# Layer 0 schedule: adjacency tile builds and the splitting of x into two-part rows spread over more steps, with per-block waits on the dense row loads

A Trainium2 kernel in raw Bass, reviewed for correctness before it was run.

## The reference

~~~python
import numpy as np
import jax
import jax.numpy as jnp
def _softmax(x, axis=-1):
    return jax.nn.softmax(x, axis=axis)
def _gelu(x):
    return jax.nn.gelu(x, approximate=True)
def _silu(x):
    return jax.nn.silu(x)
def _sigmoid(x):
    return jax.nn.sigmoid(x)
def _layernorm(x, axis=-1, eps=1e-05):
    m = jnp.mean(x, axis=axis, keepdims=True)
    v = jnp.var(x, axis=axis, keepdims=True)
    return (x - m) / jnp.sqrt(v + eps)
def _scatter_add(tgt, idx, src, axis=0):
    return tgt.at[idx].add(src)
def _segment_sum(src, seg, n):
    return jax.ops.segment_sum(src, seg, n)
kernel_name = 'mk_gnn_resnorm_d2_gnn_r16_9d10c2'
def setup_inputs(seed: int=0):
    np.random.seed(seed)
    _w = jnp.asarray
    def _rec_inputs():
        import jax
        import jax.numpy as jnp
        _gk = jax.random.key(seed)
        x = -0.0002117 + 1 * jax.random.normal(jax.random.fold_in(_gk, 1), (6250, 256), jnp.float32)
        _s = jax.random.randint(jax.random.fold_in(_gk, 2), (50000,), 0, 6250, jnp.int32)
        _d = jax.random.randint(jax.random.fold_in(_gk, 3), (50000,), 0, 6250, jnp.int32)
        _loop = jnp.arange(6250, dtype=jnp.int32)
        src = jnp.concatenate([_s, _d, _loop])
        dst = jnp.concatenate([_d, _s, _loop])
        _o = jnp.argsort(dst, stable=True)
        src = src[_o]
        dst = dst[_o]
        return (x, src, dst)
    x, src, dst = _rec_inputs()
    def _L0_gnn_setup():
        import jax, jax.numpy as jnp
        import numpy as np
        N_NODES = 6250
        N_EDGES = 20000
        D_IN, D_HID, D_OUT = (256, 1024, 256)
        BN_EPS = 1e-05
        key = jax.random.key(seed)
        ks = jax.random.split(key, 6)
        x = jax.random.normal(ks[0], (N_NODES, D_IN), dtype=jnp.float32)
        edge_index = jax.random.randint(ks[1], (2, N_EDGES), 0, N_NODES, dtype=jnp.int64)
        W1 = jax.random.normal(ks[2], (D_IN, D_HID), dtype=jnp.float32) * (1.0 / np.sqrt(D_IN))
        b1 = jnp.zeros((D_HID,), dtype=jnp.float32)
        gamma = jnp.ones((D_HID,), dtype=jnp.float32)
        beta = jnp.zeros((D_HID,), dtype=jnp.float32)
        W2 = jax.random.normal(ks[3], (D_HID, D_OUT), dtype=jnp.float32) * (1.0 / np.sqrt(D_HID))
        b2 = jnp.zeros((D_OUT,), dtype=jnp.float32)
        return {'x': x, 'edge_index': edge_index, 'W1': W1, 'b1': b1, 'gamma': gamma, 'beta': beta, 'W2': W2, 'b2': b2}
    _L0_gnn_all = _L0_gnn_setup()
    _L0_gnn_in = {k: v for k, v in _L0_gnn_all.items() if k in ('W1', 'b1', 'gamma', 'beta', 'W2', 'b2')}
    del _L0_gnn_all
    def _L1_gnn_setup():
        import jax, jax.numpy as jnp
        import numpy as np
        N, E, D, H = (625, 20000, 256, 256)
        key = jax.random.key(seed)
        ks = jax.random.split(key, 8)
        s = 1.0 / np.sqrt(D)
        return {'x': jax.random.normal(ks[0], (N, D), jnp.float32), 'edge_index': jax.random.randint(ks[1], (2, E), 0, N, dtype=jnp.int32), 'W1': jax.random.normal(ks[2], (H, D), jnp.float32) * s, 'b1': jnp.zeros((H,), jnp.float32), 'W2': jax.random.normal(ks[3], (H, H), jnp.float32) * s, 'b2': jnp.zeros((H,), jnp.float32), 'W3': jax.random.normal(ks[4], (H, H), jnp.float32) * s, 'b3': jnp.zeros((H,), jnp.float32)}
    _L1_gnn_all = _L1_gnn_setup()
    _L1_gnn_in = {k: v for k, v in _L1_gnn_all.items() if k in ('W1', 'b1', 'W2', 'b2', 'W3', 'b3')}
    del _L1_gnn_all
    return {'x': x, 'src': src, 'dst': dst, 'L0_gnn_W1': _L0_gnn_in['W1'], 'L0_gnn_b1': _L0_gnn_in['b1'], 'L0_gnn_gamma': _L0_gnn_in['gamma'], 'L0_gnn_beta': _L0_gnn_in['beta'], 'L0_gnn_W2': _L0_gnn_in['W2'], 'L0_gnn_b2': _L0_gnn_in['b2'], 'L1_gnn_W1': _L1_gnn_in['W1'], 'L1_gnn_b1': _L1_gnn_in['b1'], 'L1_gnn_W2': _L1_gnn_in['W2'], 'L1_gnn_b2': _L1_gnn_in['b2'], 'L1_gnn_W3': _L1_gnn_in['W3'], 'L1_gnn_b3': _L1_gnn_in['b3']}
def reference(x, src, dst, L0_gnn_W1, L0_gnn_b1, L0_gnn_gamma, L0_gnn_beta, L0_gnn_W2, L0_gnn_b2, L1_gnn_W1, L1_gnn_b1, L1_gnn_W2, L1_gnn_b2, L1_gnn_W3, L1_gnn_b3):
    import jax
    import jax.numpy as jnp
    def _L0_gnn_ref(x, edge_index, W1, b1, gamma, beta, W2, b2):
        import jax, jax.numpy as jnp
        import numpy as np
        N_NODES = 6250
        N_EDGES = 20000
        D_IN, D_HID, D_OUT = (256, 1024, 256)
        BN_EPS = 1e-05
        src, dst = (edge_index[0], edge_index[1])
        agg = jax.ops.segment_sum(x[src], dst, num_segments=x.shape[0])
        h = agg + x
        h1 = h @ W1 + b1
        mean = jnp.mean(h1, axis=0)
        var = jnp.mean(jnp.square(h1 - mean), axis=0)
        h1 = (h1 - mean) * jax.lax.rsqrt(var + BN_EPS) * gamma + beta
        h1 = jax.nn.relu(h1)
        out = jax.nn.relu(h1 @ W2 + b2)
        return out
    def _L1_gnn_ref(x, edge_index, W1, b1, W2, b2, W3, b3):
        import jax, jax.numpy as jnp
        import numpy as np
        N, E, D, H = (625, 20000, 256, 256)
        n = x.shape[0]
        loop = jnp.arange(n, dtype=edge_index.dtype)
        src = jnp.concatenate([edge_index[0], loop])
        dst = jnp.concatenate([edge_index[1], loop])
        deg = jax.ops.segment_sum(jnp.ones_like(dst, jnp.float32), dst, num_segments=n)
        dinv = jnp.where(deg > 0, jax.lax.rsqrt(deg), 0.0)
        norm = dinv[src] * dinv[dst]
        def layer(h, W, b):
            h = h @ W.T
            msg = h[src] * norm[:, None]
            agg = jax.ops.segment_sum(msg, dst, num_segments=n)
            return jax.nn.relu(agg + b)
        h = layer(x, W1, b1)
        h = layer(h, W2, b2)
        h = layer(h, W3, b3)
        return h
    edge_index = jnp.stack([src, dst])
    x = _layernorm(x + _L0_gnn_ref(x, edge_index, L0_gnn_W1, L0_gnn_b1, L0_gnn_gamma, L0_gnn_beta, L0_gnn_W2, L0_gnn_b2), axis=-1)
    x = _layernorm(x + _L1_gnn_ref(x, edge_index, L1_gnn_W1, L1_gnn_b1, L1_gnn_W2, L1_gnn_b2, L1_gnn_W3, L1_gnn_b3), axis=-1)
    return x
_drawn_inputs = setup_inputs
def setup_inputs(seed=0):
    import zlib
    import numpy as np
    out = dict(_drawn_inputs(seed))
    spreads = {'L0_gnn_b1': (0.0, 0.8),
     'L0_gnn_gamma': (1.0, 0.2),
     'L0_gnn_beta': (0.0, 0.1),
     'L0_gnn_b2': (0.0, 0.1),
     'L1_gnn_b1': (0.0, 0.314),
     'L1_gnn_b2': (0.0, 0.1),
     'L1_gnn_b3': (0.0, 0.1)}
    factors = {}
    for name, (base, spread) in spreads.items():
        noise = np.random.default_rng([zlib.crc32(name.encode()), seed]).standard_normal(out[name].shape)
        drawn = base * np.exp(spread * noise) if base else spread * noise
        out[name] = jnp.asarray(drawn.astype(out[name].dtype))
    for name, factor in factors.items():
        out[name] = (out[name] * factor).astype(out[name].dtype)
    return out
~~~

## The kernel before

This version passed the check below.

Parts that the change does not touch are left out, as marked.

~~~python
import itertools
from contextlib import ExitStack
import concourse.bass as bass
from concourse import mybir
F32 = mybir.dt.float32
BF16 = mybir.dt.bfloat16
F32R = mybir.dt.float32r
FP16 = mybir.dt.float16
I32 = mybir.dt.int32
U8 = mybir.dt.uint8
U16 = mybir.dt.uint16
U32 = mybir.dt.uint32
ALU = mybir.AluOpType
ACT = mybir.ActivationFunctionType
AX_X = mybir.AxisListType.X
P = 128
TILES = 8
SLOTS = 4
WIN = 128
CHUNK = 256
PAD_DST = 8192
EPS = 1e-5
MARGIN = 55
DENSE = ((0, 16), (28, 44), (56, 72), (82, 90))
HALF = -1
SUPER = 16
PAIR = 2
SPAN = 12
TALLY = 96
NARROW = 32
STRIPS = 4
HALVES = 1
EACH = TILES // (HALVES * STRIPS)
PITCH = NARROW // EACH
BLOCKS = 7
PAIRS = 4
HALVED = 2
UPPER = -4096
FRONT = 4
HALFRUNS = 4
QUAD = 4
SLOTS0 = 3
def gnn_kernel(nc, x, src, dst, w1, b1, gamma, beta, w2, b2, wl, bl, out):
    N, D = x.shape
    E = src.shape[0]
    HID = w1.shape[1]
    DH, HT = D // P, HID // P
    HP = HT // 2
    GE = TILES * P
    NG = -(-E // GE)
    TAIL = E - (NG - 1) * GE
    NWIN = -(-N // WIN)
    NCOL = max(N, NWIN * WIN) + WIN
    NB = -(-N // P)
    NCH = N // CHUNK
    REM = N - NCH * CHUNK
    BPC = CHUNK // P
    REMB = N - (NB - 1) * P
    HB = 8
    NHB = (NB - 1) // HB
    NROW = NHB + 1
    assert NG <= P and 0 < REM <= P and D == 2 * P and HT % 2 == 0 and NCH % 2 == 0
    assert N < PAD_DST - WIN and NB == NROW * BLOCKS and NB - 1 == NHB * HB
    ND = len(DENSE)
    DG = [g1 - g0 for g0, g1 in DENSE]
    DT = [n * TILES for n in DG]
    NSG = [-(-n // SUPER) for n in DT]
    G0, T0, S0 = ([sum(n[:d]) for d in range(ND + 1)] for n in (DG, DT, NSG))
    NT, NS, MSG = T0[ND], S0[ND], max(NSG)
    STEP = ND * NB
    assert all(g1 < NG for g0, g1 in DENSE) and 4 < NSG[0] and MSG <= 8
    SPARSE = [k for k in range(NG) if k == HALF or not any(g0 <= k < g1 for g0, g1 in DENSE)]
    NSP = len(SPARSE)
    NTP = G0[ND] * TILES
    assert SUPER == PAIR * TILES and NG % PAIR == 0
    assert all(g0 % PAIR == 0 and g1 % PAIR == 0 for g0, g1 in DENSE)
    EVERY = list(range(NG))
    DLOADS = NB // BLOCKS
    ENDS = [8, 20, 32, NSP - 8]
    BEGUN = [0, 7, 19, 19]
    CLOSING = {i: 2 for i in range(NSP - 7, NSP - 2)}
    LATER = range(1, 4)
    STEPS_AT = {a: [[] for _ in range(NSP)] for a in LATER}
    BETWEEN = {a: [] for a in LATER}
    for a in LATER:
# ... lines 86 to 90 left out
        for b in range(BEGUN[a]):
            if b < len(early):
                STEPS_AT[a - 1][early[b]].append((a, 0, b))
            else:
                BETWEEN[a].append((a, 0, b))
    def retire_plan(added, pairs):
        last = max(added)
        per = E / N
        ready = []
        for c in range(NCH + 1):
            lo, hi = c * CHUNK - MARGIN, (c + 1) * CHUNK + MARGIN
            ready.append((max(added[k] for k in range(NG) if k * GE < hi * per and (k + 1) * GE > lo * per), c))
        ready.sort()
        at, when = [[] for _ in range(last + 1)], 0
        for t, c in ready:
            when = max(t, when)
            when = min(when + (len(at[when]) > (when >= pairs)), last)
            at[when].append(c)
        return at
    def bounds(added, at):
        when = {c: t for t, cs in enumerate(at) for c in cs}
        least, most = [], []
        for k in range(NG):
            here = min(int((k + 0.5) * GE * N / E) // CHUNK, NCH)
            gone = [c for c in when if when[c] < added[k]]
            least.append(max([CHUNK * (c + 1) for c in gone if c < here], default=0))
            most.append(min([CHUNK * c for c in gone if c > here], default=PAD_DST))
            assert here not in gone
        return least, most
    RUNS0 = [divmod(j, 2) for j in range(HALFRUNS)]
    FIRST0 = [S0[d] + QUAD * q for d, q in RUNS0]
    assert all(NSG[d] == 2 * QUAD for d, q in RUNS0) and FIRST0 == list(range(0, QUAD * HALFRUNS, QUAD))
    TILES0 = QUAD * SUPER * HALFRUNS
    DGROUPS = [k for g0, g1 in DENSE for k in range(g0, g1)]
    LIGHT = DGROUPS[:TILES0 // TILES]
    HALFS = (DGROUPS[TILES0 // TILES] if TILES0 % TILES else None, HALF, HALF, HALF)
    assert TILES0 % TILES in (0, TILES // 2)
    SPARSE0 = [k for k in range(NG) if k not in LIGHT]
    NS0 = len(SPARSE0)
    def spread(things, s0, s1):
        at = [[] for _ in range(NS0)]
        for n, t in enumerate(things):
            at[s0 + n * (s1 - s0) // len(things)].append(t)
        return at
    BEGIN = 2
    TURN = NS0 // 2 if HALFRUNS else BEGIN
    TILES_AT = [a + b for a, b in zip(spread(range(TILES0), BEGIN, TURN), spread(range(TILES0, NT), TURN, NS0 - 1))]
    BUILT0 = [max(s for s in range(NS0) if t in TILES_AT[s]) for t in range(QUAD * SUPER - 1, TILES0, QUAD * SUPER)]
    READY0, END0 = (BUILT0[0] + 2 if HALFRUNS else 0), NS0 - 9
    WINDOW0 = [(READY0 + j * (END0 - READY0) // HALFRUNS, READY0 + (j + 1) * (END0 - READY0) // HALFRUNS)
               for j in range(HALFRUNS)]
    assert all(s0 >= b + 2 for (s0, s1), b in zip(WINDOW0, BUILT0))
    STEPS0 = [[] for _ in range(NS0)]
    for j, (s0, s1) in enumerate(WINDOW0):
        for s, steps in enumerate(spread(range(j * NB, (j + 1) * NB), s0, s1)):
            STEPS0[s] += steps
    NSTEP0 = HALFRUNS * NB
    added0 = [0] * NG
    for s, k in enumerate(SPARSE0):
        added0[k] = s
    for t in range(TILES0):
        k, j = DGROUPS[t // TILES], t // (QUAD * SUPER)
        added0[k] = max(added0[k], WINDOW0[j][1])
    added1 = [max([i for i, g in enumerate(SPARSE) if g == k] + [1 + ENDS[d] for d, (g0, g1) in enumerate(DENSE) if g0 <= k < g1])
              for k in range(NG)]
    assert max(added1) == NSP - 1
    AT0, AT1 = retire_plan(added0, NS0), retire_plan(added1, NSP - 4)
    assert max(added0) == NS0 - 1
    bound0, bound1 = bounds(added0, AT0), bounds(added1, AT1)
    LEAST = [max(a, b) for a, b in zip(bound0[0], bound1[0])]
    MOST = [min(a, b) for a, b in zip(bound0[1], bound1[1])]
    ORDER0 = [c for cs in AT0 for c in cs]
    ORDER1 = [c for cs in AT1 for c in cs]
    assert sorted(ORDER0) == sorted(ORDER1) == list(range(NCH + 1)) and ORDER0[-1] == NCH
    TURN0 = {c: r for r, c in enumerate(ORDER0)}
    FIRST = [T0[d] + g * SUPER for d in range(ND) for g in range(NSG[d])]
    LAST = [T0[d] + min(DT[d], (g + 1) * SUPER) - 1 for d in range(ND) for g in range(NSG[d])]
    assert sum(TILES_AT, []) == list(range(NT))
    READ = 5
    PARTS_AT = [list(range(3 * s - 3, min(3 * s, NCH + 1))) if HALFRUNS and s else [] for s in range(NS0)]
    assert not HALFRUNS or (sum(PARTS_AT, []) == list(range(NCH + 1)) and not any(PARTS_AT[READY0 - 1:]))
    PLAN, owed = [], []
    for s in range(NS0):
        steps = iter(STEPS0[s])
        def one_step():
            return [("dense", k, 0) for k in itertools.islice(steps, 1)]
        def hidden_products(cs):
            work = []
            for c in cs:
                if c != cs[0]:
                    work.append(("own", TURN0[c], 0))
                for pr in range(HP):
                    work += [("hidden", TURN0[c], pr)] + one_step()
            return work
        work = [("strips", s, 0)] + one_step() + hidden_products(owed)
        work += ([] if owed else one_step()) + [("sums", s, 0)] + [("own", TURN0[c], 0) for c in AT0[s][:1]]
        owed = AT0[s]
        work += [("dense", k, 0) for k in steps]
        if s == NS0 - 1:
            work += hidden_products(owed)
        more = [("tile", t, 0) for t in TILES_AT[s]]
        for n, c in enumerate(PARTS_AT[s]):
            more.insert((n + 1) * (len(more) + 1) // 4, ("part", c, 0))
        behind = [[] for _ in work]
        for n, m in enumerate(more):
            behind[(2 * n + 1) * len(work) // (2 * len(more))].append(m)
        PLAN.append([x for w, ms in zip(work, behind) for x in (w, *ms)])
    x1_d = nc.dram_tensor("x1_d", (N, D), F32).ap()
    tables = [nc.dram_tensor(f"table{i}_d", (N, D), F32).ap() for i in range(2)]
    parts = [nc.dram_tensor(f"parts{i}_d", (NB * P, HALVED * D), F32).ap() for i in range(2)]
    h_d = nc.dram_tensor("h_d", ((NCH + 1) * P, HT * CHUNK), F32).ap()
    NBP = NB + NB % 2
    ad_d = nc.dram_tensor("ad_d", (ND, P, MSG, NBP * P), U8).ap()
    assert (DLOADS - 1) * BLOCKS // 2 + PAIRS == NBP // 2 and BLOCKS < 2 * PAIRS
    src_d = nc.dram_tensor("src_d", (NG, GE), F32).ap()
    with ExitStack() as ctx:
        def sb(name, shape, dt=F32):
            return ctx.enter_context(nc.sbuf_tensor(name, shape, dt))
        def sem(name):
            return ctx.enter_context(nc.semaphore(name))
        ps = ctx.enter_context(nc.psum_tensor("ps", [P, 8, 512], F32))
        iota = sb("iota", [P, P])
        iotap = sb("iotap", [P, 1])
        ident = sb("ident", [P, P])
        ones = sb("ones", [P, 1])
        zeros = sb("zeros", [P, DH])
# ... lines 217 to 226 left out
        ctl = sb("ctl", [1, NG], I32)
        offs = sb("offs", [1, NT], I32)
        bases = sb("bases", [1, NS], I32)
        early = sb("early", [1, 1], I32)
        least = sb("least", [1, 2, NG])
        LIMIT = (P - 1, SPAN - 1, -1, 0, TALLY - 1, 0, -1)
        LIMITS = len(LIMIT)
# ... lines 234 to 236 left out
        with nc.sbuf_tensor("ring", [P, SLOTS, TILES, D], F32) as ring:
            split0 = ring[:, SLOTS0, :, :].rearrange("p t d -> p (t d)").rearrange(
                "p (u b e d) -> p u b e d", u=2, b=BPC, e=HALVED)
        sb("ringlow", [P, SLOTS0, TILES, D])
        hbuf0 = sb("hbuf0", [P, QUAD, HALVED * D], F32R)
        hot = sb("hot", [P, 2, TILES, NARROW])
        place = sb("place", [P, 2, HALVES, WIN])
# ... lines 244 to 255 left out
        bnbias = sb("bnbias", [P, HT])
        xs = sb("xs", [P, 2, BPC, D])
        with nc.sbuf_tensor("us", [P, 2, DH, CHUNK], F32) as us:
            xparts = us[:, :, :, :].rearrange("p u b d -> p (u b d)").rearrange("p (u b d) -> p u b d", u=2, b=BPC)
            turned = us[0:NG, :, :, :].rearrange("p u h n -> p (u h n)")
        wide0 = sb("wide0", [P, 2, QUAD, P], F32R)
        LEFT = WIN // 2
        TOOK = LEFT + 2 * WIN
# ... lines 264 to 268 left out
        gmin_i = turned[:, at + 9 + NB:at + 10 + NB].bitcast(I32)
        assert TALLY <= WIN and at + 10 + NB <= 2 * DH * CHUNK
        lnst = sb("lnst", [P, BPC, 6])
        lnmv = sb("lnmv", [P, BPC, 2])
        lnstd = sb("lnstd", [P, BPC])
        lnrec = sb("lnrec", [P, BPC])
        gcol = sb("gcol", [NG, 5 + 5 * TILES])
        pcur = sb("pcur", [P, 1])
# ... lines 277 to 281 left out
        TB = 4
        JW = NBP // 2 * SPAN
        SETUP = 4 * GE + HALVES * P
        BUILD = max(SETUP, 2 * NBP * P // 4 + TB * (P // 2) + TB * (JW // 2))
        VCOLS = max(BUILD + P // 2 + JW // 2 + 2 * P + 3 * NTP, (2 * HALVED + 7) * BPC * D)
# ... lines 287 to 298 left out
        u_at[0] = 0
        ts = part(vreg, 2 * BPC * D).rearrange("p (u b d) -> p u b d", u=2, b=BPC)
        x1s = part(vreg, 2 * BPC * D).rearrange("p (u b d) -> p u b d", u=2, b=BPC)
        split = part(vreg, 2 * BPC * HALVED * D).rearrange("p (u b e d) -> p u b e d", u=2, b=BPC, e=HALVED)
        ownrows = part(vreg, 2 * BPC * D).rearrange("p (u b d) -> p u b d", u=2, b=BPC)
        yt = part(vreg, BPC * D).rearrange("p (b d) -> p b d", b=BPC)
        assert u_at[0] <= VCOLS
        rel_f, lo_f, key_f, hi_f = (vreg[0:NG, i * GE:(i + 1) * GE] for i in range(4))
        mask_f = us[0:NG, :, :, :].rearrange("p s h n -> p (s h n)")
        DEGC = -(-NCOL // 8) * 8
        ACOLS = MSG * 2 * PAIRS * P // 4
        BCOLS = BLOCKS * HALVED * D
        KCOLS = DEGC + DH * HID + HT * (NCH + 1) * 6
        UCOLS = max(KCOLS + 2 * HT * CHUNK, 2 * ACOLS + BCOLS + 2 * MSG * P)
        u_at[0] = 0
        with nc.sbuf_tensor("ureg", [P, UCOLS], F32) as ureg:
# ... lines 315 to 323 left out
        wide = sb("wide", [P, 2, MSG, P], F32R)
        assert ACOLS + BCOLS + 2 * MSG * P <= KCOLS
        abuf.append(sb("abuf1", [P, MSG, 2 * PAIRS * P], U8))
        with nc.sbuf_tensor("hbuf1", [P, BLOCKS, HALVED * D], F32R) as hbuf1:
            hbufs = (hbuf, hbuf1)
        sb("between", [P, KCOLS + HT * CHUNK - (2 * ACOLS + BCOLS + 2 * MSG * P)])
        quads = sb("quads", [P, 2, QUAD, 2 * PAIRS * P], U8)
        assert 2 * QUAD * 2 * PAIRS * P <= 4 * HT * CHUNK
        RAW = 3 * DH * D
        wraw = [acc[:, 1, NCOL - RAW + i * DH * D:NCOL - RAW + (i + 1) * DH * D].rearrange("p (h d) -> p h d", h=DH)
# ... lines 334 to 338 left out
        GS = TILES * D
# ... lines 340 to 343 left out
        tabx = flat[:, 3 * GS:4 * GS].rearrange("p (b d) -> p b d", b=HB)
        assert HB * D == GS
        s_const = sem("s_const")
        s_edge = [sem(f"s_edge{i}") for i in range(2)]
# ... lines 348 to 357 left out
        s_kc = sem("s_kc")
        s_pad = sem("s_pad")
        s_wtp = sem("s_wtp")
        s_wtc = sem("s_wtc")
# ... lines 362 to 382 left out
        s_partl = [sem(f"s_partl{i}") for i in range(2)]
        s_partst = [sem(f"s_partst{i}") for i in range(2)]
        s_quad = [sem(f"s_quad{i}") for i in range(2)]
        s_row = [sem(f"s_row{i}") for i in range(QUAD)]
        s_wide0 = sem("s_wide0")
        s_step0 = sem("s_step0")
        s_dacc0 = sem("s_dacc0")
        aggs = [{
# ... lines 391 to 393 left out
            "kept": sem(f"s_kept{a}"),
            "sum": sem(f"s_sum{a}"),
            "acc": sem(f"s_acc{a}"),
        } for a in range(4)]
# ... lines 398 to 411 left out
        mlps = {"relu": sem("s_relu"), "y": sem("s_ym"), "v": sem("s_vm"), "std": sem("s_stdm"),
                "xl": [sem(f"s_xlm_{i}") for i in range(2)], "st": [sem(f"s_stm_{i}") for i in range(2)],
                "tb": [sem(f"s_tbm_{i}") for i in range(2)], "tbzero": (0, 0),
                "zero": 0, "vzero": 0, "stzero": (0, 0), "xzero": (0, 0), "lnzero": 0}
        gx = {k: sem(f"s_x{k}") for k in ("src", "tab", "oh", "gm", "rows", "hot", "sum", "acc", "go")}
        NCH1 = NCH + 1
        SPOT, TURNS = END0 + 1, 19
        STATS_AT = list(range(NS0 - 2 - HT, NS0 - 2))
        WELL = len(sum(AT0[:STATS_AT[0]], []))
        EVEN, ODD = NCH // 2 + 1, NCH // 2
        STEPS = [9, 3, 3, 6]
        ADDED, NORMED = 2, 4
        STORES = [32, 16, 16, 16]
        WIDE = REM // 16 * 16
        slow_sems = retiring("x", True, True)
        slow = []
        for a in range(4):
            s = dict(slow_sems)
            before = max(a - 1, 0)
            s["zero"] = a * NCH1
            s["xzero"] = (a * EVEN, a * ODD)
            s["vzero"] = sum(STEPS[1:a]) * NCH1
            s["stzero"] = tuple(sum(STORES[1:a]) * n for n in (EVEN, ODD))
            s["tbzero"] = tuple(16 * before * n for n in (EVEN, ODD))
            s["yzero"] = before * NCH1
# ... lines 437 to 441 left out
        for a in range(1, 4):
# ... lines 443 to 447 left out
            s["xzero"] = ((a - 1) * EVEN, (a - 1) * ODD)
            s["vzero"] = sum(STEPS[1:a]) * NCH1
            s["stzero"] = tuple(sum(STORES[1:a]) * n for n in (EVEN, ODD))
            s["tbzero"] = tuple(16 * (a - 1) * n for n in (EVEN, ODD))
        assert ORDER1.index(NCH) >= NCH - 1
        block = ctx.enter_context(nc.Block())
        def blocks_stored(eng, n):
            for u in range(2):
                if len(range(u, n, 2)):
                    eng.wait_ge(s_bst[u], 16 * len(range(u, n, 2)))
        def wait(eng, s, n):
            if not isinstance(n, int) or n > 0:
                eng.wait_ge(s, n)
        def order(eng, s, begun=0):
# ... lines 462 to 467 left out
        KEYS = 15
# ... lines 469 to 475 left out
        def blocks(n):
            return [(b, min(P, n - b * P)) for b in range(-(-n // P))]
        def rows_of(t, c):
            v = t[cols(c), :]
# ... lines 480 to 486 left out
        MORDER = ORDER0[:-3:-1] + sorted(ORDER0[:-2])
        MLOAD = 12
        def step_of(a, d, b):
            return ((a - 1) * ND + d) * NB + b
        def rows_loaded(a, u, e):
            fed = a * STEP + sum(CLOSING.values())
            loads = 2 + (fed + BLOCKS - ((BLOCKS if e else FRONT))) // BLOCKS
            return 16 * len(range(u, loads, 2))
        def stored(eng, s, per):
            eng.wait_ge(s["st"][0], s["stzero"][0] + per * EVEN)
# ... lines 497 to 502 left out
        SOURCE = (x, tables[0], tables[1], tables[0])
        OWNBANK = (1, 0, 0, 0)
        BUILDBANK = 2
# ... lines 506 to 512 left out
        def rows_landed(a, i):
            groups, slots = (SPARSE, SLOTS) if a else (SPARSE0, SLOTS0)
            return 16 * sum(len(gathered(a, groups[n])) for n in range(i % slots, i + 1, slots))
        def load_edges(eng, t, e, landed):
            most, at = (NG - 1) // 16 * 16, (NG - 1) * GE
# ... lines 518 to 533 left out
        def store_tile(eng, s, to, buf, u, c, landed):
            if c < NCH or "rem" not in s:
                eng.dma_start(rows_of(to, c), tile_of(buf, u, c)).then_inc(landed, 16)
                return
# ... lines 538 to 547 left out
                return
            if a == 0:
                eng.wait_ge(s["v"], v + r * K + K - 2)
            else:
                eng.wait_ge(s["ra"], s["razero"] + r + 1)
            store_tile(eng, s, tables[a % 2], ts, u, c, s["tb"][u])
            eng.wait_ge(s["v"], v + r * K + K)
            halved = split[:, u, :, :, :].rearrange("p b e d -> p b (e d)")
            eng.dma_start(rows_of(parts[a % 2], c), halved if c < NCH else halved[0:REM, 0, :]).then_inc(s["st"][u], 16)
        @block.sync
        def _(sp):
            sp.wait_ge(s_const, 1)
            load_edges(sp, src_i, src, s_edge[0])
            sp.dma_start(w1_s, w1.rearrange("(h p) n -> p h n", p=P)).then_inc(s_wts, 16)
            for l in range(3):
                sp.dma_start(wraw[l], wl[l].rearrange("(h p) n -> p h n", p=P)).then_inc(s_wts, 16)
            for i, v in enumerate((b1, gamma, beta)):
                sp.dma_start(bnrow[i * HT:(i + 1) * HT, :], v.rearrange("(m p) -> m p", p=P)).then_inc(s_wts, 16)
            for i, v in enumerate((b2, *bl)):
                sp.dma_start(bias_bc[:, i, :], v.rearrange("(a n) -> a n", a=1).to_broadcast([P, D])).then_inc(s_wts, 16)
            sp.wait_ge(s_edgef, 1)
            sp.dma_start(src_d[:, :], src_f).then_inc(s_srcst, 16)
            def store_block(g):
                sp.wait_ge(s_ba, LAST[g] + 1)
                d = max(d for d in range(ND) if S0[d] <= g)
                sp.dma_start(ad_d[d, :, g - S0[d], :],
                             aclear[g % 2].bitcast(U8)).then_inc(s_bst[g % 2], 16)
            def load_part(c):
                u = c % 2
                wait(sp, s_part, 2 * (c - 1))
                sp.dma_start(tile_of(xparts, u, c), rows_of(x, c)).then_inc(s_partl[u], 16)
            def store_part(c):
                u = c % 2
                sp.wait_ge(s_part, 2 * (c + 1))
                halved = split0[:, u, :, :, :].rearrange("p b e d -> p b (e d)")
                sp.dma_start(rows_of(parts[1], c), halved if c < NCH else halved[0:REM, 0, :]).then_inc(s_partst[u], 16)
            def load_quad(m):
                j, c = m // DLOADS, m % DLOADS
                d, q = RUNS0[j]
                blocks_stored(sp, FIRST0[j] + QUAD)
                wait(sp, s_wide0, (m - 1) * BLOCKS)
                sp.dma_start(quads[:, m % 2, :, :], ad_d[d, :, QUAD * q:QUAD * (q + 1), pairs(c)]).then_inc(s_quad[m % 2], 16)
            def load_row(k):
                b = k % NB
                wait(sp, s_step0, k - QUAD + 1)
                sp.dma_start(hbuf0[:, k % QUAD, :].bitcast(F32), parts[1][b * P:(b + 1) * P, :]).then_inc(s_row[k % QUAD], 16)
            sp.wait_ge(s_idx, 8)
            if HALFRUNS:
                load_part(0)
                load_part(1)
            sp.wait_ge(s_key, KEYS)
            load_own(sp, 0, fast[0], 0, ORDER0[0])
            sp.wait_ge(s_bz, 1)
            for t in parts:
                sp.dma_start(t[N:NB * P, :], vreg[0:P - REMB, 0:HALVED * D]).then_inc(s_pad, 16)
            for work in PLAN:
                for what, n, pr in work:
                    if what == "part":
                        store_part(n)
                        if n + 2 <= NCH:
                            load_part(n + 2)
                    if what == "dense":
                        if n == 0:
                            for u in range(2):
                                sp.wait_ge(s_partst[u], 16 * len(range(u, NCH + 1, 2)))
                            sp.wait_ge(s_pad, 32)
                            load_quad(0)
                            for k in range(QUAD - 1):
                                load_row(k)
                        if n % BLOCKS == 0 and n + BLOCKS < NSTEP0:
                            load_quad(n // BLOCKS + 1)
                        if n + QUAD - 1 < NSTEP0:
                            load_row(n + QUAD - 1)
                    if what == "tile" and n in LAST:
                        store_block(LAST.index(n))
                    if what == "own" and n < NCH:
                        load_own(sp, 0, fast[0], n + 1, ORDER0[n + 1])
                    if what == "hidden" and pr == HP - 1 and n < NCH - 1:
                        store_hidden(sp, fast[0], n)
            sp.wait_ge(aggs[0]["acc"], NS0)
            if HALFRUNS:
                sp.wait_ge(s_dacc0, QUAD * HALFRUNS)
            sp.wait_ge(s_done, 1)
            sp.dma_start(w2_s, w2.rearrange("(m p) n -> p m n", p=P)).then_inc(s_w2, 16)
            full = (NB - 1) * P
            sp.dma_start(deg[0:NB - 1, :], degrow[0:1, 0:full]).then_inc(s_degl, 16)
            sp.dma_start(deg[NB - 1:NB, 0:N - full], degrow[0:1, full:N]).then_inc(s_degl, 16)
            for r, c in enumerate(MORDER):
                load_residual(sp, x, 0, mlps, r, c)
                if r > 0:
                    store_rows(sp, 0, mlps, r - 1, MORDER[r - 1])
            store_rows(sp, 0, mlps, NCH, MORDER[NCH])
            tabled(sp, mlps)
            for a in range(1, 4):
                if a > 1:
                    sp.wait_ge(s_done, a)
                load_own(sp, a, fast[a], 0, ORDER1[0])
                load_own(sp, a, fast[a], 1, ORDER1[1])
                if a == 3:
                    load_residual(sp, x1_d, 3, fast[3], 0, ORDER1[0])
                for r, c in enumerate(ORDER1):
                    if r + 2 <= NCH:
                        load_own(sp, a, fast[a], r + 2, ORDER1[r + 2])
                    if a == 3 and r + 1 <= NCH:
                        load_residual(sp, x1_d, 3, fast[3], r + 1, ORDER1[r + 1])
                    store_rows(sp, a, fast[a], r, c)
                if a < 3:
                    tabled(sp, fast[a])
            stored(sp, fast[3], STORES[3])
            sp.wait_ge(s_rem, 48)
            sp.wait_ge(s_done, 4)
        @block.gpsimd
        def _(pool):
# ... lines 661 to 669 left out
            for i, row in enumerate((LEAST, MOST)):
                k = 0
                while k < NG:
                    e = k
                    while e < NG and row[e] == row[k]:
                        e += 1
                    pool.memset(least[:, i, k:e], float(row[k]))
# ... lines 677 to 707 left out
        def _(act):
            def roots(a, s, r, n):
                rows, nb = min(n, P), len(blocks(n))
                act.wait_ge(s["v"], s["vzero"] + r * STEPS[a] + NORMED)
                act.activation(lnstd[0:rows, 0:nb], lnmv[0:rows, 0:nb, 1], ACT.Sqrt,
                               bias=eps[0:rows, :]).then_inc(s["std"], 1)
            def scale_rows(a, s, r, c):
                u, n = r % 2, size(c)
                q, bs = slice(0, min(n, P)), blocks(n)
                act.wait_ge(s["v"], s["vzero"] + r * STEPS[a] + 1)
                wait(act, s["tb"][u], s["tbzero"][u] + 16 * (r // 2))
                for b, _ in bs:
                    ins = act.activation(ts[q, u, b, :], yt[q, b, :], ACT.Relu,
                                         scale=dinv[q, c * BPC + b:c * BPC + b + 1])
                ins.then_inc(s["ra"], 1)
            def keep_strips(a, i):
                g = aggs[a]
                wait(act, g["sum"], i - 1)
                act.wait_ge(g["strip"], i + 1)
                act.copy(strips[:, i % 2, :], ps[:, 4, 0:HALVES * D]).then_inc(g["kept"], 1)
# ... lines 728 to 731 left out
            def keep_hidden(s, r, pr):
                v, n = hidden_half(r), size(ORDER0[r])
                if pr == 0 and v == 0:
                    wait(act, s["hst"], 16 * min(r, NCH - 1))
                act.wait_ge(s["stats"], r * HP + pr + 1)
                act.copy(hs[:, v, 2 * pr:2 * pr + 2, 0:n],
# ... lines 738 to 804 left out
            for i, work in enumerate(PLAN):
                if i == BEGIN:
                    flag = regular(act)
                    clear_block(0)
                    act.wait_ge(s_relg, 1)
                for what, n, pr in work:
                    if what == "strips":
                        keep_strips(0, n)
                    if what == "tile" and n - SUPER // 2 in FIRST[:-1]:
                        clear_block(FIRST.index(n - SUPER // 2) + 1)
                    if what == "tile":
                        for w in range(min(2 * n // 3, TALLY), min(2 * (n + 1) // 3, TALLY)):
                            tally_up(w)
                    if what == "dense":
# ... lines 819 to 833 left out
            def load_rows(n, e, stored_by):
# ... lines 835 to 837 left out
                s, order, per = stored_by
                last = max(order.index(c) for c in range((b0 + l1 - 1) // BPC + 1))
                for u in range(2):
                    act.wait_ge(s["st"][u], s["stzero"][u] + per * len(range(u, last + 1, 2)))
                act.dma_start(hbufs[n % 2][:, l0:l1, :].bitcast(F32), parts[(a - 1) % 2][(b0 + l0) * P:(b0 + l1) * P, :].rearrange(
                    "(b p) d -> p b d", p=P)).then_inc(s_rl[n % 2][e], 16)
            def widen(k):
# ... lines 845 to 849 left out
                act.copy(wide[:, k % 2, 0:ns, :], one_block(abuf[n % 2][:, 0:ns, :], n % DLOADS, bl)).then_inc(s_wide, 1)
                if bl == BLOCKS - 1 and n + 2 < 3 * ND * DLOADS:
                    load_block(n + 2)
            def feed(k, stored_by):
                n, bl = k // BLOCKS, k % BLOCKS
                if k + 2 < 3 * STEP:
                    widen(k + 2)
                if bl in (FRONT - 1, BLOCKS - 1) and n + 2 < 3 * ND * DLOADS:
                    load_rows(n + 2, bl // FRONT, stored_by)
            for r, c in enumerate(MORDER):
# ... lines 860 to 909 left out
        def _(pe):
# ... lines 911 to 969 left out
            def group_sums(a, i):
# ... lines 971 to 973 left out
                for h in range(DH):
                    for u in range(HALVES):
                        ins = pe.matmul(ps[:, 5, h * WIN:(h + 1) * WIN], strips[:, i % 2, u * D + h * P:u * D + (h + 1) * P],
                                        place[:, n % 2, u, :], start=(u == 0), stop=(u == HALVES - 1))
                ins.then_inc(g["sum"], 1)
            def build(t):
                pe.wait_ge(s_oh, t + 1)
# ... lines 981 to 983 left out
            def dense_step0(k):
                j, b = k // NB, k % NB
                pe.wait_ge(s_row[k % QUAD], (k // QUAD + 1) * 16)
                pe.wait_ge(s_wide0, k + 1)
                if b == 0:
                    wait(pe, s_dacc0, QUAD * j)
                for e in range(HALVED):
                    for h in range(DH):
                        ins = pe.matmul(ps[:, 6 + h, :].rearrange("p (s n) -> p s n", n=P),
                                        hbuf0[:, k % QUAD, e * D + h * P:e * D + (h + 1) * P], wide0[:, k % 2, :, :],
                                        start=(b == 0 and e == 0), stop=(b == NB - 1 and e == HALVED - 1))
                ins.then_inc(s_step0, 1)
            def transpose_own(a, s, r, c):
# ... lines 997 to 1028 left out
            def general(a):
                s = slow[a]
                def rows_by_source(k, m, n, start, stop):
                    pe.wait_ge(gx["tab"], (k * NROW + (m + 1)) * 16)
                    for b in range(n):
                        pe.wait_ge(gx["oh"], k * NB + (m * HB + b + 1))
                        rows = REMB if stop else P
                        for j in range(TILES):
                            ins = pe.matmul(ps[:, j, 0:D], ohx[0:rows, j * P:(j + 1) * P], tabx[0:rows, b, :],
                                            start=start and b == 0, stop=stop)
                        ins.then_inc(gx["gm"], 1)
                pe.wait_ge(gx["go"], a + 1)
# ... lines 1041 to 1155 left out
        def _(dve):
# ... lines 1157 to 1175 left out
            step(dve.tensor_reduce(gcol[:, 0:1], tmin, AX_X, ALU.min))
            dve.tensor_scalar(relg[:, :], dst_f, gcol[:, 0:1], 255.0, ALU.subtract, ALU.min).then_inc(s_relg, 1)
            dve.tensor_tensor(by_tile(rel_f), by_tile(dst_f), tmin.unsqueeze(2).to_broadcast([NG, TILES, P]), ALU.subtract)
            step(dve.tensor_scalar(gcol[:, 2 + 2 * TILES:2 + 3 * TILES], tmin, gcol[:, 0:1], None, ALU.subtract))
# ... lines 1180 to 1190 left out
            step(dve.tensor_reduce(gcol[:, 1:2], tmax, AX_X, ALU.max))
            dve.tensor_tensor(gcol[:, 1:2], gcol[:, 1:2], widest[:, 1:2], ALU.max).then_inc(s_edgef, 1)
            by_edge(1, rel)
            by_edge(2, dstt)
# ... lines 1195 to 1269 left out
            def make_hot(a, n, k):
                g = aggs[a]
                wait(dve, g["sum"], n - 1)
                dve.tensor_tensor(hot[:, n % 2, :, :], rel[:, k, :].unsqueeze(2).to_broadcast([P, TILES, NARROW]),
                                  iota[:, 0:NARROW].unsqueeze(1).to_broadcast([P, TILES, NARROW]), ALU.is_equal)
                dve.tensor_tensor(place[:, n % 2, :, :], shift[:, k, :].unsqueeze(2).to_broadcast([P, HALVES, WIN]),
                                  iota[:, :].unsqueeze(1).to_broadcast([P, HALVES, WIN]), ALU.is_equal).then_inc(g["hot"], 1)
            def add_group(a, i, k):
                g = aggs[a]
                start, = columns(ctl, k, 1, N - 1)
                wait(dve, g["acc"], i)
                dve.wait_ge(g["sum"], i + 1)
                add(a, start, ps[:, 5, :]).then_inc(g["acc"], 1)
            def degrees(step):
# ... lines 1284 to 1310 left out
            def add_tile(t, starts):
# ... lines 1312 to 1316 left out
                if t == 0:
                    dve.wait_ge(s_pad, 32)
                dve.wait_ge(s_bm, t + 1)
                wait(dve, s_ba, t)
# ... lines 1321 to 1323 left out
            def make_part(c):
# ... lines 1325 to 1331 left out
                dve.wait_ge(s_partl[u], 16 * (c // 2 + 1))
                wait(dve, s_partst[u], 16 * (c // 2))
                t, upper, rest = xparts[q, u, 0:nb, :], split0[q, u, 0:nb, 0, :], split0[q, u, 0:nb, 1, :]
                step(dve.tensor_scalar(upper.bitcast(I32), t.bitcast(I32), UPPER, None, ALU.bitwise_and))
                dve.tensor_tensor(rest, t, upper, ALU.subtract).then_inc(s_part, 1)
            def add_quad(j, n):
# ... lines 1338 to 1340 left out
                for m, g in enumerate([*range(0, QUAD, 2), *range(1, QUAD, 2)]):
                    if g == 1:
                        dve.wait_ge(s_dacc0, QUAD * j + m)
                    to = acc[:, :, bass.ds(starts[g], P)]
                    dve.tensor_tensor(to, to, ps[:, 6:8, g * P:(g + 1) * P], ALU.add).then_inc(s_dacc0, 1)
                dve.wait_ge(s_dacc0, QUAD * (j + 1))
            def hidden_in(s, r, adds):
                dve.wait_ge(s["tt"], s["zero"] + r + 1)
# ... lines 1349 to 1421 left out
            def general(a):
# ... lines 1423 to 1436 left out
                with dve.Fori(0, NG) as n:
# ... lines 1438 to 1447 left out
                    with dve.Fori(0, NWIN) as w:
                        one_hot(hotx, relx[:, :]).then_inc(gx["hot"], 1)
                        dve.wait_ge(gx["hot"], k * NWIN + w + 1)
                        dve.tensor_scalar(relx[:, :], relx[:, :], -float(WIN), None, ALU.add)
                        dve.wait_ge(gx["sum"], k * NWIN + w + 2)
                        add(a, w * WIN, ps[:, 7, :], a == 0).then_inc(gx["acc"], 1)
                        dve.wait_ge(gx["acc"], k * NWIN + w + 2)
# ... lines 1455 to 1567 left out
_INS = ['x', 'src', 'dst', 'L0_gnn_W1', 'L0_gnn_b1', 'L0_gnn_gamma', 'L0_gnn_beta', 'L0_gnn_W2', 'L0_gnn_b2',
        'L1_gnn_W1', 'L1_gnn_b1', 'L1_gnn_W2', 'L1_gnn_b2', 'L1_gnn_W3', 'L1_gnn_b3']
def kernel(**inputs):
# ... lines 1571 to 1576 left out
    for name in _INS:
        a = _np.ascontiguousarray(inputs[name])
        arrays[f"in_{name}_dram"] = a
        t[name] = nc.dram_tensor(f"in_{name}_dram", a.shape, _mybir.dt.from_np(a.dtype), kind="ExternalInput").ap()
    out = nc.dram_tensor("out_0_dram", t["x"].shape, _mybir.dt.float32, kind="ExternalOutput").ap()
# ... lines 1582 to 1587 left out
~~~

## The change

The change evens out the first aggregation's plan. After the first 64 tiles, the remaining adjacency tiles are spread uniformly over steps 11 to 69, and the 25 x-splitting parts are spread over steps 1 to 18 instead of three per step over steps 1 to 9. Dense products still begin at step 12. Instead of waiting once for every part, each `load_row` now waits for the store of the chunk that holds its block, and for the padding rows only at the last block; an assert checks that each part comes well before the first dense step that reads it.

~~~diff
--- before.py
+++ after.py
@@ -132,10 +132,10 @@
         for n, t in enumerate(things):
             at[s0 + n * (s1 - s0) // len(things)].append(t)
         return at
     BEGIN = 2
-    TURN = NS0 // 2 if HALFRUNS else BEGIN
-    TILES_AT = [a + b for a, b in zip(spread(range(TILES0), BEGIN, TURN), spread(range(TILES0, NT), TURN, NS0 - 1))]
+    TURN, OPENING = 11, QUAD * SUPER
+    TILES_AT = [a + b for a, b in zip(spread(range(OPENING), BEGIN, TURN), spread(range(OPENING, NT), TURN, NS0 - 2))]
     BUILT0 = [max(s for s in range(NS0) if t in TILES_AT[s]) for t in range(QUAD * SUPER - 1, TILES0, QUAD * SUPER)]
     READY0, END0 = (BUILT0[0] + 2 if HALFRUNS else 0), NS0 - 9
     WINDOW0 = [(READY0 + j * (END0 - READY0) // HALFRUNS, READY0 + (j + 1) * (END0 - READY0) // HALFRUNS)
                for j in range(HALFRUNS)]
@@ -166,10 +166,11 @@
     FIRST = [T0[d] + g * SUPER for d in range(ND) for g in range(NSG[d])]
     LAST = [T0[d] + min(DT[d], (g + 1) * SUPER) - 1 for d in range(ND) for g in range(NSG[d])]
     assert sum(TILES_AT, []) == list(range(NT))
     READ = 5
-    PARTS_AT = [list(range(3 * s - 3, min(3 * s, NCH + 1))) if HALFRUNS and s else [] for s in range(NS0)]
-    assert not HALFRUNS or (sum(PARTS_AT, []) == list(range(NCH + 1)) and not any(PARTS_AT[READY0 - 1:]))
+    PARTS_AT = spread(range(NCH + 1), 1, 19)
+    assert all(min(s for s in range(NS0) if k in STEPS0[s]) > 1 + max(s for s in range(NS0) if k // BPC in PARTS_AT[s])
+               for k in range(NB))
     PLAN, owed = [], []
     for s in range(NS0):
         steps = iter(STEPS0[s])
         def one_step():
@@ -589,8 +590,11 @@
                 sp.dma_start(quads[:, m % 2, :, :], ad_d[d, :, QUAD * q:QUAD * (q + 1), pairs(c)]).then_inc(s_quad[m % 2], 16)
             def load_row(k):
                 b = k % NB
                 wait(sp, s_step0, k - QUAD + 1)
+                sp.wait_ge(s_partst[b // BPC % 2], 16 * (b // BPC // 2 + 1))
+                if b == NB - 1:
+                    sp.wait_ge(s_pad, 32)
                 sp.dma_start(hbuf0[:, k % QUAD, :].bitcast(F32), parts[1][b * P:(b + 1) * P, :]).then_inc(s_row[k % QUAD], 16)
             sp.wait_ge(s_idx, 8)
             if HALFRUNS:
                 load_part(0)
@@ -607,11 +611,8 @@
                         if n + 2 <= NCH:
                             load_part(n + 2)
                     if what == "dense":
                         if n == 0:
-                            for u in range(2):
-                                sp.wait_ge(s_partst[u], 16 * len(range(u, NCH + 1, 2)))
-                            sp.wait_ge(s_pad, 32)
                             load_quad(0)
                             for k in range(QUAD - 1):
                                 load_row(k)
                         if n % BLOCKS == 0 and n + BLOCKS < NSTEP0:
~~~

## The check

The check is the build for the chip, then a run in the instruction-level simulator with its race detector on. The run must end, and the outputs must be finite and agree with the reference within bounds. The ways it can end:

A. it passes
B. a data race: two accesses to the same memory (SBUF, PSUM or DRAM) that nothing orders, a PSUM bank conflict among them
C. a semaphore race: a wait that different increments can meet, or an increment or clear that is not ordered with a wait and can change what the wait sees
D. deadlock or hang: instructions wait on each other for ever, whether the build finds the cycle, the simulator stops, or the run times out
E. NaN or inf turns up in an output or on the way
F. wrong values: finite, but they differ from the reference by more than the check allows
G. a read of memory that was never written or still holds another tile's data, or an access out of bounds
H. the build refuses the kernel: no space, an operand or instruction that the hardware rules do not allow, or a check of the builder such as low-precision accumulation
I. the chip stops the program with an error

## The review, before the run

Constants: NG=104, NB=49, NCH=24, NS0=72, TILES0=256, NT=448.

**Plan arithmetic, safe.**
- Tile 63 lands at step 10, tile 127 at 20, tile 191 at 30 and tile 255 at 40.
- READY0 stays 12 and END0 stays 63. The windows stay (12,24), (24,37), (37,50), (50,63), so the `BUILT0` assert holds (12≥12, 24≥22, 37≥32, 50≥42).
- STEPS0, AT0, LEAST and MOST do not move. The last tile is at step 69.

**Quad loads, safe.** `load_quad(7)` is issued at dense step 42 (step 22) and needs block 7, whose store SP issues at tile 127 (step 20). The later pairs are 35 against 30 and 48 against 40. `load_quad(0)` at step 12 needs tile 63 at step 10. SP never waits for a store it issues later.

**DRAM ordering of `parts[1]`, safe.**
- Block b belongs to chunk b//2. The wait `16 * (b // BPC // 2 + 1)` on `s_partst[b // BPC % 2]` is that chunk's store.
- `make_part(c)` waits `16 * (c // 2)` before it refills the half, so two stores never share one semaphore in flight.
- Block 48 also waits `s_pad` 32.
- The new assert holds: the last block steps at 23 and its part is at 18. The three-step lead of `load_row` fits too.

**Deadlock, none found.** SP blocks in `store_part(n)` on a DVE instruction at the same plan position. Row, quad and part loads are issued at the same or earlier positions.

**SBUF reuse, the least trusted place.** The removed waits also guarded on-chip memory.
- `split0` is a view of `ring[:, SLOTS0]`, and the `with` that holds `ring` closes at once. `sb("ringlow", [P, SLOTS0, TILES, D])` then takes slots 0 to 2 and `hbuf0` comes next. `hbuf0` is 4·512 = 2048 floats per partition; ring slot 3 is 8·256 = 2048. `hbuf0` therefore lies exactly on `split0`: rows 0 and 1 on half 0, rows 2 and 3 on half 1.
- `xparts` is a view of `us`, whose `with` also closes before `wide0` is allocated. `us` is 2·2·256 = 1024 floats and `wide0` is 2·4·128 = 1024, so `wide0` lies on `xparts`.

Before, parts ended at step 9. The assert `not any(PARTS_AT[READY0 - 1:])` and the SP wait for all of `s_partst` at dense step 0 kept the two uses apart. Now part c runs at step 1 + 18c//25, so parts 16 to 24 run at steps 12 to 18, among the dense steps.

Step 12 in detail:
- The work list is strips, dense 0, dense 1, sums, dense 2 to 4. Part 16 falls behind dense 1.
- At dense 0, SP issues `load_row(0..3)` into all of `hbuf0`. Rows 0 and 1 wait only for part 0's store, rows 2 and 3 for part 1's. No wait printed there names the stores of parts 14 and 15, issued at step 11 from the same bytes. By the Trainium skill's "DMA: Bandwidth & Descriptors", sharing a queue does not order a DMA that reads bytes after the earlier DMA that writes them; here the stores read the bytes and the row loads write them, a pair which that rule does not cover.
- DVE then runs `make_part(16)`, writing `split0[:, 0]`. It waits for `s_partl` and for part 14's store. No visible wait there names `s_row` or `s_step0`, and its write is unordered with the DMA of row 1 and with PE's read of `hbuf0[:, 1]`.
- `load_part(16)`, issued at step 11, fills `xparts[:, 0]`, while ACT's widening for step 0 fills `wide0[:, 0]` on the same bytes. `load_part` waits only for `s_part`.

Lines 1325 to 1331 of `make_part` are not shown. The before version had no need of a dense wait there, and such a wait could not order the row DMA against part 14's store anyway.

Without a detector this would give corrupt dense products. With it on, the overlapping unordered accesses are reported first.

**Numerics and PSUM banks** are unchanged.

Chances: A 4%, B 88%, C 1%, D 2%, E 0.5%, F 3%, G 1%, H 0.5%, I 0%.

Forecast: B

## The result

The version read memory that it had not written, or went out of bounds.

~~~text
RuntimeError: Attempt to read data for sbuf tensor us (id: 48) accessed memory that's potentially conflicting with
  - wide0 (line 209, 
~~~

## The repair

A later version passed the same check. Against the failing version:

~~~diff
--- before.py
+++ after.py
@@ -128,19 +128,19 @@
     SPARSE0 = [k for k in range(NG) if k not in LIGHT]
     NS0 = len(SPARSE0)
     def spread(things, s0, s1):
         at = [[] for _ in range(NS0)]
         for n, t in enumerate(things):
             at[s0 + n * (s1 - s0) // len(things)].append(t)
         return at
     BEGIN = 2
     TURN, OPENING = 11, QUAD * SUPER
-    TILES_AT = [a + b for a, b in zip(spread(range(OPENING), BEGIN, TURN), spread(range(OPENING, NT), TURN, NS0 - 2))]
+    TILES_AT = [a + b for a, b in zip(spread(range(OPENING), BEGIN, TURN), spread(range(OPENING, NT), TURN, NS0 - 4))]
     BUILT0 = [max(s for s in range(NS0) if t in TILES_AT[s]) for t in range(QUAD * SUPER - 1, TILES0, QUAD * SUPER)]
     READY0, END0 = (BUILT0[0] + 2 if HALFRUNS else 0), NS0 - 9
     WINDOW0 = [(READY0 + j * (END0 - READY0) // HALFRUNS, READY0 + (j + 1) * (END0 - READY0) // HALFRUNS)
                for j in range(HALFRUNS)]
     assert all(s0 >= b + 2 for (s0, s1), b in zip(WINDOW0, BUILT0))
     STEPS0 = [[] for _ in range(NS0)]
     for j, (s0, s1) in enumerate(WINDOW0):
         for s, steps in enumerate(spread(range(j * NB, (j + 1) * NB), s0, s1)):
             STEPS0[s] += steps
@@ -161,21 +161,20 @@
     MOST = [min(a, b) for a, b in zip(bound0[1], bound1[1])]
     ORDER0 = [c for cs in AT0 for c in cs]
     ORDER1 = [c for cs in AT1 for c in cs]
     assert sorted(ORDER0) == sorted(ORDER1) == list(range(NCH + 1)) and ORDER0[-1] == NCH
     TURN0 = {c: r for r, c in enumerate(ORDER0)}
     FIRST = [T0[d] + g * SUPER for d in range(ND) for g in range(NSG[d])]
     LAST = [T0[d] + min(DT[d], (g + 1) * SUPER) - 1 for d in range(ND) for g in range(NSG[d])]
     assert sum(TILES_AT, []) == list(range(NT))
     READ = 5
-    PARTS_AT = spread(range(NCH + 1), 1, 19)
-    assert all(min(s for s in range(NS0) if k in STEPS0[s]) > 1 + max(s for s in range(NS0) if k // BPC in PARTS_AT[s])
-               for k in range(NB))
+    PARTS_AT = [list(range(3 * s - 3, min(3 * s, NCH + 1))) if HALFRUNS and s else [] for s in range(NS0)]
+    assert not HALFRUNS or (sum(PARTS_AT, []) == list(range(NCH + 1)) and not any(PARTS_AT[READY0 - 1:]))
     PLAN, owed = [], []
     for s in range(NS0):
         steps = iter(STEPS0[s])
         def one_step():
             return [("dense", k, 0) for k in itertools.islice(steps, 1)]
         def hidden_products(cs):
             work = []
             for c in cs:
                 if c != cs[0]:
@@ -585,39 +584,39 @@
             def load_quad(m):
                 j, c = m // DLOADS, m % DLOADS
                 d, q = RUNS0[j]
                 blocks_stored(sp, FIRST0[j] + QUAD)
                 wait(sp, s_wide0, (m - 1) * BLOCKS)
                 sp.dma_start(quads[:, m % 2, :, :], ad_d[d, :, QUAD * q:QUAD * (q + 1), pairs(c)]).then_inc(s_quad[m % 2], 16)
             def load_row(k):
                 b = k % NB
                 wait(sp, s_step0, k - QUAD + 1)
-                sp.wait_ge(s_partst[b // BPC % 2], 16 * (b // BPC // 2 + 1))
-                if b == NB - 1:
-                    sp.wait_ge(s_pad, 32)
                 sp.dma_start(hbuf0[:, k % QUAD, :].bitcast(F32), parts[1][b * P:(b + 1) * P, :]).then_inc(s_row[k % QUAD], 16)
             sp.wait_ge(s_idx, 8)
             if HALFRUNS:
                 load_part(0)
                 load_part(1)
             sp.wait_ge(s_key, KEYS)
             load_own(sp, 0, fast[0], 0, ORDER0[0])
             sp.wait_ge(s_bz, 1)
             for t in parts:
                 sp.dma_start(t[N:NB * P, :], vreg[0:P - REMB, 0:HALVED * D]).then_inc(s_pad, 16)
             for work in PLAN:
                 for what, n, pr in work:
                     if what == "part":
                         store_part(n)
                         if n + 2 <= NCH:
                             load_part(n + 2)
                     if what == "dense":
                         if n == 0:
+                            for u in range(2):
+                                sp.wait_ge(s_partst[u], 16 * len(range(u, NCH + 1, 2)))
+                            sp.wait_ge(s_pad, 32)
                             load_quad(0)
                             for k in range(QUAD - 1):
                                 load_row(k)
                         if n % BLOCKS == 0 and n + BLOCKS < NSTEP0:
                             load_quad(n // BLOCKS + 1)
                         if n + QUAD - 1 < NSTEP0:
                             load_row(n + QUAD - 1)
                     if what == "tile" and n in LAST:
                         store_block(LAST.index(n))
~~~

## Which parts matter

Each of these was run through the same check:

- only the part of the repair at lines 137 to 137 (from `TILES_AT = [a + b for a, b in zip(spread(range(OPENING), BEGIN, TURN),`) of the failing version: read memory that it had not written, or went out of bounds, as before
- only the part of the repair at lines 170 to 172 (from `PARTS_AT = spread(range(NCH + 1), 1, 19)`) of the failing version: passed the check
- only the part of the repair at lines 594 to 596 (from `sp.wait_ge(s_partst[b // BPC % 2], 16 * (b // BPC // 2 + 1))`) of the failing version: read memory that it had not written, or went out of bounds, as before
- only the part of the repair at lines 615 to 615 (from `load_quad(0)`) of the failing version: deadlocked ("DeadlockException: Deadlock detected! / simulate(): machine quiescent with 17 timeline(s) still parked — deadlock: /   core 0 I-13235: parked on SemWait { wait: SyncWait { sync_type: semaphore, id: 150, ant_name: Some("s_row0"), wait_mode: sem_ge_imm, wait_value: Some(16), wait_reg: None }, receive_overhead_ns: 12 }")

## Why

**The shared bytes.** `xparts` is a view of `us`, and the `with` that holds `us` closes before `wide0` is allocated. `us` is 2·2·256 = 1024 floats per partition and `wide0` is 2·4·128 = 1024. The tool message confirms that they overlap. Each half of `xparts` (2·256 = 512 floats) matches a half of `wide0` (4·128 = 512). The code relies on every part being finished before the first dense step widens a block.

**How the change breaks it.** Before, `PARTS_AT` put three parts in each of steps 1 to 8, so part 24 fell in step 9, and the assert `not any(PARTS_AT[READY0 - 1:])` kept steps 11 onward free of parts. `spread(range(NCH + 1), 1, 19)` puts part c at step 1 + 18c//25. Part 15 is at step 11, part 16 at step 12 and part 24 at step 18. Window 0 starts at step 12 with dense steps 0 to 4. Nine parts therefore fall inside the dense phase.

**Order of events.**
- `load_part(16)` is issued at part 14's place in step 11 and fills `xparts[:, 0]`.
- At dense step 0 SP issues `load_quad(0)`. By then it has passed `store_part(15)`, which waits for `s_part` 32, so parts 0 to 15 have already been read out.
- ACT's widening then writes `wide0`, whose half 0 is the bytes of `xparts[:, 0]`.
- Part 16 lies behind dense step 1 in the plan. Its `make_part` reads `t`, a slice of `xparts`, and those bytes now belong to `wide0`.

The simulator refuses such a read: "Attempt to read data for sbuf tensor us (id: 48) accessed memory that's potentially conflicting with - wide0". The message names neither the instruction nor the half. Part 16 is the earliest candidate by this count, but the widening code (lines 819 to 833) and lines 1325 to 1331 are left out.

**Which lines cure it.** The run with only lines 170 to 172 restored passed. Those lines bring back the early parts and the old assert. All uses of `xparts` then precede the dense phase, so they remove the cause rather than silence the check.

- The `TILES_AT` end (`NS0 - 4`) has nothing to do with it: alone it fails as before, and the passing part-run lacks it.
- Removing the per-block waits in `load_row` alone also fails as before. Those waits are there to order the DRAM rows, not the bytes that `xparts` and `wide0` share.
- Restoring SP's blanket wait alone deadlocks. At dense step 0, in step 12, SP waits for all 13 stores on `s_partst[0]` and all 12 on `s_partst[1]`. In SP's own stream only parts 0 to 15 come earlier, eight on each semaphore. `store_part(16)` to `store_part(24)` come later, so SP waits for itself. `load_row(0)` is never issued, and the wait for `s_row0` at 16, which PE's first `dense_step0` makes, stays parked.

**What is not settled.** `hbuf0` and `split0` overlap by the same arithmetic, but no run reported that pair. In the passing part-run, no printed wait on `s_partst` puts part 24's store out of `split0` before the first row loads into `hbuf0`, and the check accepted it. The blanket wait supplies that order explicitly in the full repair.

## On a chip

Probably yes: ACT could overwrite a loaded chunk of x before DVE splits it, or a later `load_part` could overwrite widened blocks that PE is reading, giving wrong sums with no error. This rests on the shared bytes in the code and on the Trainium skill's "Trainium Architecture — The Big Picture", which says that engines run in parallel and are ordered only by semaphores. No printed wait orders these two uses, and no chip run is shown.

## The review in hindsight

The review named the cause but chose another letter. It found `wide0` lying on `xparts`, counted parts 16 to 24 into steps 12 to 18, and pointed at `load_part(16)` against ACT's widening on "the same bytes".

The step that went wrong is "With it on, the overlapping unordered accesses are reported first." It assumed without checking that the race detector speaks before any other test. The two uses go through different tensors, `us` and `wide0`, so the simulator's rule about bytes that belong to another tensor applies as well. Tracing one more line would have shown that this was possible: `make_part(16)`, behind dense step 1 in the plan, reads `t` from `xparts` when ACT may already have written `wide0`, so that plain read can be refused.

It also led with `hbuf0` on `split0` and gave `wide0` on `xparts` second. The run stopped on the second pair, and no run shown objected to the first.

No run shown contradicts its deadlock analysis of the version as changed, but that version's run stopped at the refused read and so did not test it to the end.

## What to carry to other kernels

When a schedule change moves work later, list every tensor that shares bytes with the buffers of that work, compare the last use of one with the first use of the other in step numbers, and find the wait that orders them, because plan steps alone do not order engines. An assert that each row is produced before it is consumed does not replace one that keeps two phases apart in shared SBUF. If the old uses really do end after the new ones begin, a blanket wait at the boundary can deadlock: here it made SP wait for stores later in its own stream. When two differently named tensors alias, expect the simulator's refusal of a read as well as a race report.
